# A change to a kernel

A Trainium2 kernel in Tile. Each change is traced through the code before it is run; then its result is given, and at the end why.

## The inputs

From the reference program:

~~~python
kernel_name = 'mk_gnn_preln_d1_gnn_r8_3a1a56'
_drawn_inputs = setup_inputs
def setup_inputs(seed: int=0):
    np.random.seed(seed)
    _w = jnp.asarray
    def _rec_inputs():
        import jax
        import jax.numpy as jnp
        _gk = jax.random.key(seed)
        x = -0.0009044 + 1 * jax.random.normal(jax.random.fold_in(_gk, 1), (12500, 32), jnp.float32)
        src = jax.random.randint(jax.random.fold_in(_gk, 2), (400000,), 0, 12500, jnp.int32)
        dst = jax.random.randint(jax.random.fold_in(_gk, 3), (400000,), 0, 12500, jnp.int32)
        _o = jnp.argsort(dst, stable=True)
        src = src[_o]
        dst = dst[_o]
        edge_attr_32 = 0.000196303 + 1.00016 * jax.random.normal(jax.random.fold_in(_gk, 11), (400000, 32), jnp.float32)
        return (x, src, dst, edge_attr_32)
    x, src, dst, edge_attr_32 = _rec_inputs()
    def _L0_gnn_setup():
        import jax, jax.numpy as jnp
        import numpy as np
        N_NODES = 6250
        N_EDGES = 100000
        X_DIM = 32
        E_DIM = 32
        HID = 64
        OUT = 32
        key = jax.random.key(seed)
        ks = jax.random.split(key, 6)
        x = jax.random.normal(ks[0], (N_NODES, X_DIM), dtype=jnp.float32)
        edge_index = jax.random.randint(ks[1], (2, N_EDGES), 0, N_NODES, dtype=jnp.int64)
        edge_attr = jax.random.normal(ks[2], (N_EDGES, E_DIM), dtype=jnp.float32)
        in_dim = 2 * X_DIM + E_DIM
        W1 = jax.random.normal(ks[3], (in_dim, HID), dtype=jnp.float32) * (1.0 / np.sqrt(in_dim))
        b1 = jnp.zeros((HID,), dtype=jnp.float32)
        W2 = jax.random.normal(ks[4], (HID, OUT), dtype=jnp.float32) * (1.0 / np.sqrt(HID))
        b2 = jnp.zeros((OUT,), dtype=jnp.float32)
        return {'x': x, 'edge_index': edge_index, 'edge_attr': edge_attr, 'W1': W1, 'b1': b1, 'W2': W2, 'b2': b2}
    _L0_gnn_all = _L0_gnn_setup()
    _L0_gnn_in = {k: v for k, v in _L0_gnn_all.items() if k in ('W1', 'b1', 'W2', 'b2')}
    del _L0_gnn_all
    return {'x': x, 'src': src, 'dst': dst, 'edge_attr_32': edge_attr_32, 'L0_gnn_W1': _L0_gnn_in['W1'], 'L0_gnn_b1': _L0_gnn_in['b1'], 'L0_gnn_W2': _L0_gnn_in['W2'], 'L0_gnn_b2': _L0_gnn_in['b2']}
def setup_inputs(seed=0):
    import zlib
    import numpy as np
    out = dict(_drawn_inputs(seed))
    spreads = {'L0_gnn_b1': (0.0, 0.1), 'L0_gnn_b2': (0.0, 0.1)}
    factors = {}
    for name, (base, spread) in spreads.items():
        noise = np.random.default_rng([zlib.crc32(name.encode()), seed]).standard_normal(out[name].shape)
        drawn = base * np.exp(spread * noise) if base else spread * noise
        out[name] = jnp.asarray(drawn.astype(out[name].dtype))
    for name, factor in factors.items():
        out[name] = (out[name] * factor).astype(out[name].dtype)
    return out
~~~

## The kernel

This version passes the check below. Parts that the changes do not touch are left out, as marked.

~~~python
from contextlib import ExitStack
import concourse.bass as bass
import concourse.tile as tile
from concourse import mybir
from concourse.masks import make_identity
from concourse._compat import with_exitstack
F32 = mybir.dt.float32
F32R = mybir.dt.float32r
F16 = mybir.dt.float16
BF16 = mybir.dt.bfloat16
I32 = mybir.dt.int32
AF = mybir.ActivationFunctionType
ALU = mybir.AluOpType
AX = mybir.AxisListType
DRAM = bass.MemoryType.DRAM
PSUM = bass.MemoryType.PSUM
SP = mybir.EngineType.SP
PE = mybir.EngineType.PE
DVE = mybir.EngineType.DVE
ACT = mybir.EngineType.Activation
POOL = mybir.EngineType.Pool
P = 128
N = 12500
E = 400000
D = 32
HID = 64
NT = 98
NP = P * NT
NS = 4
W = 32
ROWS = 24
SHIFT = 8
C = 512
J = C // P
K = C // D
HALF = K // 2
NCH = 196
S = NCH * C
SE = E // NS
TS = S // P
EP = NS * S
KEYS = 4
LOAD = 4
A1 = 7
A0 = NT // A1
MM = 4
MMC = range(2, NCH - 2)
MMX = [17 + 2 * (k * 83 // 34) for k in range(34)]
TILES = len(MMC) * MM
PLACES = TILES + len(MMX)
SLOTS = 48
PAD = 16
PAD_HOT = 24
PAD_ZERO = 32
SOME = 3
AHEAD = 4
BLOCK = 14
NB = NCH // BLOCK
FIRST = 16
LATE = NCH - 8
PIECE = 2 * A0
GP = 3
HELD = {0: (3, 'b1'), 2: (3, 'b2'), 4: (3, 'b3'), 6: (3, 'n0'), 8: (2, 'ht'), 10: (2, 'a1'), 12: (2, 'tr'), 14: (2, 'a2'), 16: (2, 'l2'), 18: (2, 'a3'), 20: (2, 'lv'), 22: (2, 'b0')}
SOON = {(3, 0): 'a0', (3, 6): 'a2', (4, 0): 'a3', (4, 6): 'b0', (5, 0): 'b1', (5, 6): 'b2'}
ROUND = 12582912.0
LOW = 1e30
BY_ACT = range(A1 - 3, A1)
BY_ACT_LATE = range(A1 - 5, A1)
ZERO = 392
WEIGHTS = 6 * HID + D + 2
EPS = 1e-5
def ap(t, offset, dims):
    return bass.AP(tensor=t.tensor, offset=t.offset + offset, ap=dims)
@with_exitstack
def gnn_kernel(ctx, tc, x, src, src_mm, src_x, src_t, dst, dst_ext, lo, lo_c, ends_b, edge_attr, weights, w1, w2, b2, out):
    nc = tc.nc
    const = ctx.enter_context(tc.tile_pool(name="const", bufs=1))
    dram = ctx.enter_context(tc.tile_pool(name="dram", bufs=1, space=DRAM))
    gathered = ctx.enter_context(tc.tile_pool(name="gathered", bufs=14))
    h_d = dram.tile([NP, D], F32, name="h_d")
    q_d = dram.tile([NP, HID], F32, name="q_d")
    pen_d = dram.tile([EP], BF16, name="pen_d")
    top_d = dram.tile([NP, D], F32, name="top_d")
    key_d = dram.tile([(TILES + len(MMX)) * P], F16, name="key_d")
    acc_d = dram.tile([NP, D], F32, name="acc_d")
    v_d = dram.tile([P, D], F32, name="v_d")
    src_i = const.tile([P, NCH, K], I32, name="src_i")
    nc.sync.dma_start(src_i[:, :MMC.start].rearrange("p c t -> p (c t)"), src[:, :MMC.start * K])
    xs = const.tile([P, NT, D], F32, name="xs")
    x_rows = x
    x_v = x.rearrange("(p t) f -> p t f", p=P)
    h_v = h_d.rearrange("(p t) f -> p t f", p=P)
    pieces = [slice(k, min(k + PIECE, NT)) for k in range(0, NT, PIECE)]
    nc.scalar.dma_start(xs[:, pieces[GP]], x_v[:, pieces[GP]])
    for k in range(GP):
        (nc.sync, nc.scalar)[k % 2].dma_start(xs[:, pieces[k]], x_v[:, pieces[k]])
    nc.sync.dma_start(src_i[:, MMC.start:].rearrange("p c t -> p (c t)"), src[:, MMC.start * K:])
    lo_i = const.tile([1, NCH, NS], I32, name="lo_i")
    nc.sync.dma_start(lo_i, lo_c.rearrange("(o c) s -> o c s", o=1))
    ident = const.tile([P, P], F32, name="ident")
    make_identity(nc, ident)
    counts = const.tile([P, W + A1 + A0], F32, name="counts")
    nc.gpsimd.iota(counts[:, :W], pattern=[[1, W]], base=1, channel_multiplier=0,
                   allow_small_or_imprecise_dtypes=True)
    nc.gpsimd.iota(counts[:, W:W + A1], pattern=[[1, A1]], base=0, channel_multiplier=A1,
                   allow_small_or_imprecise_dtypes=True)
    nc.gpsimd.iota(counts[:, W + A1:], pattern=[[1, A0]], base=0, channel_multiplier=0,
                   allow_small_or_imprecise_dtypes=True)
    below = const.tile([P, NCH // 2, 2], F32, name="below")
    key_n = const.tile([P, A1], F32, name="key_n")
    nc.gpsimd.iota(key_n, pattern=[[-1, A1]], base=0, channel_multiplier=-A1,
                   allow_small_or_imprecise_dtypes=True)
    hs = const.tile([P, 2, A1, D, A0], F32R, name="hs")
    start = const.tile([P, 2], F32, name="start")
    for s in range(NS):
        nc.gpsimd.iota(start[s * W:(s + 1) * W], pattern=[[-SHIFT, 2]], base=0, channel_multiplier=-1,
                       allow_small_or_imprecise_dtypes=True)
    place_k = const.tile([P, TILES + SLOTS], F32, name="place_k")[:, :PLACES]
    src_xi = const.tile([P, SLOTS], I32, name="src_xi")[:, :len(MMX)]
    nc.sync.dma_start(src_xi, src_x)
    wt = const.tile([P, WEIGHTS], F32, name="wt")
    nc.scalar.dma_start(wt, weights)
    wq = wt[:, 0:4 * HID]
    w1a = wt[:, 4 * HID:5 * HID]
    w1c = wt[:, 5 * HID:6 * HID]
    w2x = wt[:, 6 * HID:6 * HID + D]
    b2c = wt[:, WEIGHTS - 2:WEIGHTS - 1]
    b1c = wt[:, WEIGHTS - 1:WEIGHTS]
    ones_p = const.tile([P, P], F32, name="ones")
    nc.vector.memset(ones_p, 1.0)
    ones = ones_p[:, :1]
    lane = const.tile([P, 1], F32, name="lane")
    nc.gpsimd.iota(lane, pattern=[[0, 1]], base=0, channel_multiplier=1, allow_small_or_imprecise_dtypes=True)
    sound = const.tile([P, 1], F32, name="sound")
    eps = const.tile([P, 1], F32, name="eps")
    nc.vector.memset(eps, EPS)
    bad = const.tile([P, NB + 5, 2], F32, name="bad")
    nc.vector.memset(bad[:, NB:], 0.0)
    general_i = const.tile([1, 1], I32, name="general_i")
    late_lo = const.tile([P, NCH - 1 - LATE], F32, name="late_lo")
    def gather(c):
        n = min(K - MM * (c in MMC), (SE - c * C) // D) - (c in MMX)
        parts = []
        for k in range(0, n, SOME):
            parts.append(gathered.tile([P, SOME, D], F32, name="gh"))
            for i in range(min(SOME, n - k)):
                ins = nc.gpsimd.indirect_dma_start(
                    out=parts[-1][:, i, :], out_offset=None, in_=h_d[:, :],
                    in_offset=bass.IndirectOffsetOnAxis(ap=src_i[:, c, k + i:k + i + 1], axis=0))
                hold(c, k + i, ins)
        return parts
    if PAD:
        const.tile([P, PAD], F32, name="pad")
    early = ctx.enter_context(tc.tile_pool(name="early", bufs=2))
    raws = []
    def raw_gather(i):
        raws.append(early.tile([P, HALF, D], F32, name="xg", bufs=3))
        for k in range(HALF):
            nc.gpsimd.indirect_dma_start(
                out=raws[i][:, k, :], out_offset=None, in_=x[:, :],
                in_offset=bass.IndirectOffsetOnAxis(ap=src_i[:, i // 2, i % 2 * HALF + k:i % 2 * HALF + k + 1],
                                                    axis=0))
    for i in range(3):
        raw_gather(i)
    early_ps = ctx.enter_context(tc.tile_pool(name="early_ps", bufs=1, space=PSUM))
    ctx.enter_context(tc.manual_schedule(engines={SP, PE, DVE, ACT, POOL}))
    consts = early_ps.tile([P, C], F32, name="consts")[:, :W + A1 + A0]
# ... lines 168 to 175 left out
    def passes(iteration, name, ins):
        passed[iteration, name] = ins
    def hold(c, i, ins):
        at = HELD.get(i + c % 2 * (K - MM))
        if at and c // 2 - at[0] >= 0:
            waiting.append((ins, (c // 2 - at[0], at[1])))
        if (c, i) in SOON:
            waiting.append((ins, (0, SOON[c, i])))
    waiting = []
    hts = {}
    loaded_b, ats = {}, {}
    def group(out, of, last=None):
        nc.vector.tensor_scalar(out, of, 1.0 / A0, 0.5 / A0 - 0.5, op0=ALU.mult, op1=ALU.add)
        nc.vector.tensor_scalar(out, out, ROUND, None, op0=ALU.add)
        nc.vector.tensor_scalar(out if last is None else last, out, ROUND, None, op0=ALU.subtract)
    def places(start, stop):
        se = src_i[:, MMC.start + start:MMC.start + stop, K - MM:]
        pk = place_k[:, :len(MMC) * MM].rearrange("p (c m) -> p c m", m=MM)[:, start:stop]
        group(pk, se)
        nc.vector.scalar_tensor_tensor(pk, pk, -float(A0), se, op0=ALU.mult, op1=ALU.add)
    extras = {}
    def places_x():
        pk = place_k[:, TILES:]
        group(pk, src_xi)
        nc.vector.scalar_tensor_tensor(pk, pk, -float(A0), src_xi, op0=ALU.mult, op1=ALU.add)
    def load_key_x(c):
        if c in MMX:
            small = early.tile([P, P // 2 + A0], F32, name="kx", bufs=2)
            key = small[:, :P // 2].bitcast(F16)
            nc.scalar.dma_start(key, ap(key_d, (TILES + MMX.index(c)) * P, [[0, P], [1, P]]))
            extras[c] = key, small[:, P // 2:], []
    def one_hot_x(c):
        if c in MMX:
            key, mask, spaces = extras[c]
            for k in range(0, A1, 2):
                if k:
                    spaces.append(early.tile([P, HALF, D], F32R, name="xg", bufs=3).rearrange("p k d -> p (k d)"))
                else:
                    spaces.append(early.tile([P, ZERO], F32R, name="zero", bufs=1)[:, :2 * P])
# ... lines 215 to 220 left out
    def load_keys(c, queue=nc.scalar):
        if c in MMC and (c - MMC.start) % KEYS == 0:
            n = min(KEYS, MMC.stop - c)
            kb = early.tile([P, KEYS, MM * P], F16, name="kb", bufs=2)
            queue.dma_start(kb[:, :n], ap(key_d, (c - MMC.start) * MM * P,
                                           [[0, P], [MM * P, n], [1, MM * P]]))
            for k in range(n):
                keys[c + k] = kb[:, k]
    def hot_of(c):
        if PAD_HOT and not hots:
            early.tile([P, PAD_HOT], F32, name="pad_hot", bufs=1)
        if c not in hots:
            hots[c] = early.tile([P, A1, MM * P], F32R, name="hot", bufs=2)
        return hots[c]
    def one_hots(c, start, stop):
        if c not in MMC:
            return
        n = stop - start
        if n == 0:
            return
        nc.vector.tensor_tensor(hot_of(c)[:, start:stop], keys[c][:, None, :].to_broadcast([P, n, MM * P]),
                                key_ps[:, start:stop, None].to_broadcast([P, n, MM * P]), op=ALU.is_equal)
    def by_act(c):
        return BY_ACT_LATE if c >= NCH - 5 else BY_ACT
    def one_hots_act(c):
        if c not in MMC:
            return
        for k in by_act(c):
            away = early.tile([P, MM * P], F32, name="away", bufs=2)
            nc.scalar.activation(away, keys[c], AF.Square, bias=key_n[:, k:k + 1])
            nc.scalar.activation(hot_of(c)[:, k], away, AF.Relu, bias=ones, scale=-1.0)
    def mask_of(c):
        if c in MMC:
            masks[c] = early.tile([P, MM, A0], F32, name="mask", bufs=2)
            nc.vector.tensor_tensor(
                masks[c], place_ps[:, None, :].to_broadcast([P, MM, A0]),
                place_k[:, (c - MMC.start) * MM:(c - MMC.start + 1) * MM, None].to_broadcast([P, MM, A0]),
                op=ALU.is_equal)
    def tile(c, m):
        if c not in MMC or m == MM and c not in MMX:
            return
        if m == 0:
            mm_rows[c] = early.tile([P, MM, D], F32, name="gm", bufs=4)
        if m < MM:
            hot = [hots[c][:, k, m * P:(m + 1) * P] for k in range(A1)]
            mask, row = masks[c][:, m], mm_rows[c][:, m]
        else:
            _, mask, spaces = extras.pop(c)
            hot = [spaces[k // 2][:, k % 2 * P:(k % 2 + 1) * P] for k in range(A1)]
            row = gh[c][-1][:, SOME - 1]
        po = early_ps.tile([P, C], F32, name="pv", bufs=3)[:, :D * A0]
        for k in range(A1):
            for part in range(2):
                ins = nc.tensor.matmul(po, hot[k], hs[:, part, k].rearrange("p f a -> p (f a)"),
                                 start=(k == 0 and part == 0), stop=(k == A1 - 1 and part == 1))
        if m == 0 and c % 2 == 0:
            passes(c // 2 - 2, "n0", ins)
        passes(c // 2 - 1, "ab"[c % 2] + str(m), ins)
        of_group = po.rearrange("p (f a) -> p f a", a=A0)
        one = early.tile([P, D, A0], F32, name="one", bufs=2)
        nc.vector.tensor_tensor(one, of_group, mask[:, None, :].to_broadcast([P, D, A0]), op=ALU.mult)
        nc.vector.tensor_reduce(row, one, axis=AX.X, op=ALU.max)
    turned = set()
    def to_features(c, part):
# ... lines 285 to 287 left out
        if c not in hts:
            hts[c] = early.tile([P, K, D], F32, name="ht", bufs=4)
# ... lines 290 to 306 left out
    def load_block(b, queue=nc.scalar):
        edges = early.tile([P, 2, NS * BLOCK, J], I32, name="di")
        queue.dma_start(edges, dst[:, b])
        ends = early.tile([P, 2, NS * BLOCK], I32, name="ends")
        queue.dma_start(ends, ap(ends_b, b * 2 * NS * BLOCK, [[0, P], [NS * BLOCK, 2], [1, NS * BLOCK]]))
        loaded_b[b] = edges[:, 0], edges[:, 1], ends[:, 0], ends[:, 1]
    def make_block(b):
        di, dn, lo_b, hi_b = loaded_b.pop(b)
        at = ats[b] = early.tile([P, NS * BLOCK, J], F32, name="at")
        step = early.tile([P, NS * BLOCK, J], F32, name="step", bufs=1)
        wide = early.tile([P, NS * BLOCK], F32, name="wide", bufs=1)
        nc.vector.tensor_tensor(at, di, lo_b[:, :, None].to_broadcast([P, NS * BLOCK, J]), op=ALU.subtract)
        nc.vector.tensor_tensor(step, di, dn, op=ALU.is_gt)
        nc.vector.tensor_reduce(bad[:, b, 0:1], step, axis=AX.XY, op=ALU.max)
        nc.vector.tensor_tensor(step, di, dn, op=ALU.not_equal)
        nc.vector.scalar_tensor_tensor(at, at, 1.0, step, op0=ALU.add, op1=ALU.mult)
        nc.vector.tensor_tensor(wide, hi_b, lo_b, op=ALU.subtract)
        nc.vector.tensor_reduce(bad[:, b, 1:2], wide, axis=AX.X, op=ALU.max)
    with tc.tile_pool(name="nodes", bufs=1) as pool, tc.tile_pool(name="nodes_ps", bufs=2, space=PSUM) as ps:
        sp = pool.tile([P, TILES + len(MMX)], I32, name="sp")
        nc.scalar.dma_start(sp, src_mm)
        load_block(0, nc.sync)
        if PAD_ZERO:
            early.tile([P, PAD_ZERO], F32, name="pad_zero", bufs=1)
        zero = early.tile([P, ZERO], F32, name="zero", bufs=1)
        nc.vector.memset(zero, 0.0)
        h = pool.tile([P, NT, D], F32, name="h")
        sq = pool.tile([P, NT, D], F32, name="sq")
        lo_w = pool.tile([P, NCH], I32, name="lo_w")
        nc.scalar.dma_start(lo_w, ap(lo, 0, [[NCH, NS], [0, W], [1, NCH]]))
        shares = [(pool.tile([P, 2, PIECE], F32, name=f"st{k}"), r) for k, r in enumerate(pieces)]
        def total(out, of):
            nc.vector.tensor_reduce(out, of, axis=AX.X, op=ALU.add)
        def norm_1(st, sq, h, of):
            n = of.shape[1]
            total(st[:, 0, :n], of)
            nc.vector.scalar_tensor_tensor(h, st[:, 0, :n, None].to_broadcast([P, n, D]), -1.0 / D, of,
                                           op0=ALU.mult, op1=ALU.add)
            nc.scalar.activation(sq, h, AF.Square)
        def norm_2(st, sq):
            n = sq.shape[1]
            total(st[:, 1, :n], sq)
            nc.scalar.activation(st[:, 0, :n], st[:, 1, :n], AF.Sqrt, scale=1.0 / D, bias=eps)
        def norm_3(st, h):
            n = h.shape[1]
            nc.vector.reciprocal(st[:, 1, :n], st[:, 0, :n])
            nc.vector.scalar_tensor_tensor(h, h, 0.0, st[:, 1, :n, None].to_broadcast([P, n, D]),
                                           op0=ALU.max, op1=ALU.mult)
        raw_st, raw_sq = {}, {}
        def raw_1(i):
            raw_st[i] = early.tile([P, 2, HALF], F32, name="xt", bufs=2)
            if i // 2 not in hts:
                hts[i // 2] = early.tile([P, K, D], F32, name="ht", bufs=4)
            raw_sq[i] = hts[i // 2][:, i % 2 * HALF:(i % 2 + 1) * HALF]
            norm_1(raw_st[i], raw_sq[i], raws[i], raws[i])
        def raw_2(i):
            norm_2(raw_st[i], raw_sq[i])
        def raw_3(i):
            norm_3(raw_st[i], raws[i])
            nc.vector.transpose(raw_sq[i].rearrange("p k e -> p (k e)"),
                                raws[i].rearrange("p k f -> p (k f)"))
# ... lines 368 to 379 left out
        def q_transpose(i):
            fours = steps[i]
            rows = fours[0][1] * D
            hp = ps.tile([P, 4, P], F32, name="hp")
            for j, (k, n) in enumerate(fours):
                nc.tensor.transpose(hp[:n * D, j], h[:, k:k + n].rearrange("p t f -> p (t f)"), ident)
            hts_q.append(pool.tile([P, 4, P], F32, name="hq", bufs=2))
            nc.vector.tensor_copy(hts_q[i][:rows, :len(fours)], hp[:rows, :len(fours)])
        def q_multiply(i):
            fours = steps[i]
            qs = pool.tile([P, 16, HID], F32, name="qs", bufs=4)
            for j in range(0, len(fours), 2):
                two = fours[j:j + 2]
                pp = ps.tile([P, 8, HID], F32, name="pp", bufs=2)
                for m, (k, n) in enumerate(two):
                    nc.tensor.matmul(pp[:, 4 * m:4 * m + n].rearrange("p t o -> p (t o)"), hts_q[i][:n * D, j + m],
                                     wq[:n * D, :n * HID], start=True, stop=True)
                k, n = two[0][0] - fours[0][0], sum(n for _, n in two)
                nc.scalar.activation(qs[:, k:k + n], pp[:, :n], AF.Copy)
            k, n = fours[0][0], sum(n for _, n in fours)
            nc.sync.dma_start(q_v[:, k:k + n], qs[:, :n])
        def parts_of(k):
            r = pieces[k]
            g = slice(r.start // A0, r.stop // A0)
            return [h[:, r].rearrange("p (g a) f -> p g a f", a=A0)] + \
                [hs[:, part, g].rearrange("p g f a -> p g a f") for part in range(2)]
        def split_1(k):
            hr, h1, _ = parts_of(k)
            nc.scalar.activation(h1, hr, AF.Copy)
        def split_2(k):
            hr, h1, h2 = parts_of(k)
            nc.vector.tensor_tensor(h2, hr, h1, op=ALU.subtract)
        for k in range(2):
            split_1(k)
            q_transpose(k)
        key = pool.tile([P, TILES + len(MMX)], F32, name="key")
        key16 = pool.tile([P, TILES + len(MMX)], F16, name="key16")
        group(key, sp, key16)
        nc.sync.dma_start(key_d.rearrange("(p e) -> p e", p=P), key16)
        load_keys(MMC.start, nc.sync)
        de = pool.tile([P, EP // P + 1], I32, name="de")
        nc.sync.dma_start(de, ap(dst_ext, 0, [[EP // P, P], [1, EP // P + 1]]))
        for i in range(len(steps)):
            q_multiply(i)
            if i + 2 < len(steps):
                q_transpose(i + 2)
            if i < 5:
                (raw_2, raw_3, raw_1)[i % 3](i // 3 + i % 3 // 2)
            if i == 1:
                raw_gather(3)
            if i < len(pieces):
                split_2(i)
                if i + 2 < len(pieces):
                    split_1(i + 2)
        one_hots(2, 0, BY_ACT.start)
        one_hots_act(2)
        raw_1(2)
        places(0, FIRST)
        mask_of(2)
        raw_2(2)
        raw_3(2)
        nc.vector.tensor_tensor(late_lo, start[:, 0:1].to_broadcast([P, NCH - 1 - LATE]), lo_w[:, LATE:NCH - 1],
                                op=ALU.subtract)
        nc.vector.tensor_tensor(below, start[:, None, :].to_broadcast([P, NCH // 2, 2]), lo_w.rearrange("p (c x) -> p c x", x=2)[:, :, 0:1]
                                .to_broadcast([P, NCH // 2, 2]), op=ALU.subtract)
        pen = pool.tile([P, EP // P], BF16, name="pen")
        for k in range(0, EP // P, EP // P // 4):
            r = slice(k, k + EP // P // 4)
            nc.vector.tensor_tensor(pen[:, r], de[:, k + 1:k + 1 + EP // P // 4], de[:, r], op=ALU.not_equal)
            nc.scalar.activation(pen[:, r], pen[:, r], AF.Copy, scale=-LOW)
        nc.sync.dma_start(pen_d.rearrange("(p e) -> p e", p=P), pen)
    ea_v = edge_attr.rearrange("s f e -> (s f) e")
    with tc.tile_pool(name="edges", bufs=3) as pool, tc.tile_pool(name="edges_ps", bufs=1, space=PSUM) as ps:
        loaded = {}
        wide = {}
        windows = {}
        ofs = {}
        bases = {}
        banks = {}
        fetched = {}
        late_x = {}
        old = src_i[:, MMC.start:LATE - 4].rearrange("p c t -> p (c t)").bitcast(F32)
        late = {}
        edges = {}
        q_two = ap(q_d, 0, [[HID, NP - SHIFT], [SHIFT * HID, 2], [1, HID]])
        def load_edges(c):
            if c < NCH:
                n = min(LOAD, NCH - c) * C
                edges[c] = pool.tile([P, LOAD * C], F32, name="ea", bufs=2)
                nc.sync.dma_start(edges[c][:, :n], ea_v[:, c * C:c * C + n])
        def load_wide(t, of, c, n, queue):
            if c:
                queue.dma_start(t[:, :n], ap(of[0], of[1] + c * C, [[S, NS], [0, D], [1, n]]))
            else:
                for s in range(NS):
                    queue.dma_start(t[s * D:(s + 1) * D, :n], ap(of[0], of[1] + s * S, [[0, D], [1, n]]))
        def load(c, queue=nc.scalar):
            if c % LOAD == 0:
                n = min(LOAD, NCH - c) * C
                if c not in edges:
                    load_edges(c)
                ea = edges.pop(c)
                db = pool.tile([P, LOAD * C], I32, name="db", bufs=2)
                pb = pool.tile([P, LOAD * C], BF16, name="pb", bufs=2)
                if c:
                    load_wide(db, (dst_ext, 1), c, n, queue)
                    load_wide(pb, (pen_d, 0), c, n, queue)
                wide[c] = db, pb
                for k in range(c, min(c + LOAD, NCH)):
                    loaded[k] = [t[:, (k - c) * C:(k - c + 1) * C] for t in (ea, db, pb)]
            if c % 2 == 0:
                _, base = nc.values_load_multi_w_load_instructions(
                    lo_i[0:1, c:c + 2], engines=[SP], min_val=0, max_val=N,
                    skip_runtime_bounds_check_because="dst is a node, or N where the host pads")
                for k in range(2):
                    bases[c + k] = base[k * NS:(k + 1) * NS]
                fetched[c // 2] = pool.tile([P, 2, HID], F32, name="qf", bufs=3)
                for s in range(NS):
                    nc.sync.dma_start(fetched[c // 2][s * W:(s + 1) * W], q_two[bass.ds(bases[c][s], W)])
            windows[c] = bases.pop(c)
        def late_load(c, x, k):
            if c not in late_x:
                at = 2 * (NT - 64) * D + (c - LATE) // 2 * 4 * D
                late_x[c] = old[:, at:at + 4 * D].rearrange("p (i x f) -> p i x f", i=2, x=2)
            for i, t in enumerate((x_rows, h_d)[:1 + (c < NCH - 2)]):
                nc.sync.dma_start(late_x[c][k * W:(k + 1) * W, i, x, :], t[bass.ds(windows[c + x][k], W), :])
        def late_loads(c):
            for x in range(1 + (c < NCH - 2)):
                for k in range(NS):
                    late_load(c, x, k)
        def window_hots(c):
            if c < NCH - 2:
                of = ofs[c] = pool.tile([P, C], F32, name="of", bufs=2)
            else:
                if c == NCH - 2:
                    last_of.append(early.tile([P, KEYS, MM * P], F16, name="kb", bufs=2))
                of = ofs[c] = last_of[0][:, c % 2 * 2:c % 2 * 2 + 2].rearrange("p k e -> p (k e)").bitcast(F32)
            nc.scalar.activation(of, loaded[c][1], AF.Square, bias=below[:, c // 2, c % 2:c % 2 + 1])
            nc.scalar.activation(of, of, AF.Relu, bias=ones, scale=-1.0)
        last_of = []
        def lasts(c, last=None):
            if last is None:
                last = pool.tile([P, J, NS, W], F32R, name="last", bufs=2)
            at = ats[c // BLOCK].rearrange("p (s c) j -> p s c j", s=NS)[:, :, c % BLOCK].rearrange("p s j -> p j s")
            nc.vector.tensor_tensor(last, count_ps[:, None, None, :].to_broadcast([P, J, NS, W]),
                                    at[:, :, :, None].to_broadcast([P, J, NS, W]), op=ALU.is_equal)
            return last
        def blocks(c):
            return min(J, -(-(SE - c * C) // P))
        def add_b2(c, sm):
            n = blocks(c) * P
            sb = pool.tile([P, C], F32, name="sb", bufs=2)
            nc.scalar.activation(sb[:, :n], sm[:, :n], AF.Identity, bias=b2c)
            return sb
        def leave_1(c, sb):
            px = early_ps.tile([P, C], F32, name="pv", bufs=3).rearrange("p (j q) -> p j q", j=J)
            n = blocks(c)
            for j in range(n):
                passes(c // 2 + 1, "tr", nc.tensor.transpose(px[:, j, :], sb[:, j * P:(j + 1) * P], ident))
            so = pool.tile([P, J, 2, P], F32R, name="so", bufs=2)
            nc.scalar.activation(so[:, :n, 0], px[:, :n], AF.Copy)
            return so, px
        def leave_rest(c, so):
            n = blocks(c)
            nc.vector.tensor_tensor(so[0][:, :n, 1], so[1][:, :n], so[0][:, :n, 0].bitcast(F32), op=ALU.subtract)
        def leave_2(c, sos, last):
            n = 1 + (c < NCH - 2)
            pw = early_ps.tile([P, C], F32, name="pv", bufs=3)[:, :n * 2 * P]
            pw = pw.rearrange("p (x h q) -> p x h q", x=n, h=2)
            for x in range(2):
                for j in range(blocks(c + x)):
                    ins = nc.tensor.matmul(pw[:, x % n], last[x][:, j].rearrange("p s w -> p (s w)"),
                                           sos[x][0][:, j], start=(j == 0 and x < n),
                                           stop=(j == blocks(c + x) - 1 and x >= 2 - n))
            passes(c // 2 + 1, "lv", ins)
            wo = pool.tile([P, 2, P], F32, name="wo", bufs=2)
            if c < NCH - 6:
                nc.scalar.activation(wo, pw[:, :, 0], AF.Copy)
            else:
                nc.vector.tensor_copy(wo[:, :n], pw[:, :, 0])
            nc.vector.tensor_tensor(wo[:, :n], pw[:, :, 1], wo[:, :n], op=ALU.add)
            if c >= LATE:
                late[c] = wo
                return
            for x in range(2):
                base = windows.pop(c + x)
                for k in range(NS):
                    ins = nc.sync.dma_start(top_d[bass.ds(base[k], ROWS), :], wo[k * W:k * W + ROWS, x, k * D:(k + 1) * D])
                    if c == LATE - 2:
                        apart(ins, "stripes", before.get(k))
                        before[k] = ins
                        late_load(LATE, x, k)
        before = {}
        def apart(ins, group, after=None):
            tc.declare_no_dep(ins.ins, group=group, keep=[after.ins] if after is not None else [],
                              reason="the rows of two stripes, or of two late windows, are not the same")
            tc.add_to_no_dep_group(group, ins.ins)
        def late_rows_of(c):
            wo, n = late[c], 1 + (c < NCH - 2)
            late[c] = ow = late_x[c][:, n - 1]
            for k in range(NS):
                g = slice(k * W, (k + 1) * W)
                nc.vector.tensor_tensor(ow[g, :n], wo[g, :n, k * D:(k + 1) * D], ow[g, :n], op=ALU.max if n == 2 else ALU.add)
            if n == 2:
                nc.vector.tensor_tensor(ow, ow, late_x[c][:, 0], op=ALU.add)
            else:
                nc.vector.tensor_tensor(ow[:, 0], ow[:, 0], ew, op=ALU.max)
# ... lines 587 to 589 left out
        def rows_of(i, r, spaces):
            shares[i] = r, [t.rearrange("p (t f) -> p t f", f=D)[:, :r.stop - r.start] for t in spaces]
            for t, of in zip(shares[i][1], (top_v, h_v)):
                nc.sync.dma_start(t, of[:, r])
        def finish(i):
            r, (t, of_h) = shares.pop(i)
            nc.vector.tensor_tensor(t, t, of_h, op=ALU.max)
            nc.vector.tensor_tensor(t, t, xs[:, r], op=ALU.add)
            nc.sync.dma_start(out_v[:, r], t)
        def late_rows():
            k = NCH - 1 - LATE
            at = pool.tile([P, k], I32, name="late_i", bufs=1)
            nc.vector.tensor_scalar(at, late_lo, -1.0, None, op0=ALU.mult)
            to = pool.tile([P, k], I32, name="late_o", bufs=1)
            near = pool.tile([P, k], F32, name="near", bufs=1)
            other = pool.tile([P, k], F32, name="other", bufs=1)
            unsound = pool.tile([P, 1], F32, name="unsound", bufs=1)
# ... lines 607 to 612 left out
            nc.vector.tensor_scalar(near, near, sound, lane, op0=ALU.mult, op1=ALU.add)
            nc.vector.scalar_tensor_tensor(to, other, float(NP), near, op0=ALU.mult, op1=ALU.add)
            return at, to
        def rows_next(at):
            ew = pool.tile([P, D], F32, name="ew", bufs=1)
            nc.gpsimd.indirect_dma_start(
                out=ew, out_offset=None, in_=out[:, :],
                in_offset=bass.IndirectOffsetOnAxis(ap=at[:, NCH - 2 - LATE:], axis=0))
            return ew
        def late_out(c):
            ow = late.pop(c)
            for x in range(1 + (c < NCH - 2)):
                k = c - LATE + x
                nc.gpsimd.memset(idle, 0.0)
                apart(nc.gpsimd.indirect_dma_start(
                    out=out[:, :], out_offset=bass.IndirectOffsetOnAxis(ap=late_o[:, k:k + 1], axis=0),
                    in_=ow[:, x, :], in_offset=None, bounds_check=NP - 1, oob_is_err=False), "late")
        def into_ph(ph, pairs, start, stop):
            for s in range(NS):
                g = slice(s * D, (s + 1) * D)
                for x, (w, e) in enumerate(pairs):
                    ins = nc.tensor.matmul(ph[s][x * HID:(x + 1) * HID], w[g], e[g], start=start, stop=stop)
            return ins
        def edges_into(c):
            two = [ps.tile([P, 2, C], F32, name=f"ph{k}") for k in range(NS // 2)]
            ph = [two[s // 2][:, s % 2] for s in range(NS)]
            banks[c] = two
            passes(c // 2, "ea", into_ph(ph, [(w1c, loaded[c + x][0]) for x in range(2)], True, False))
            return ph
        def windows_into(c, ph):
            of = [ofs.pop(c + x) for x in range(2)]
            q = fetched.pop(c // 2)
            into_ph(ph, [(q[:, x], of[x]) for x in range(2)], False, False)
        def rows_into(c, ph):
            ht = [hts.pop(c + x).rearrange("p k e -> p (k e)") for x in range(2)]
            passes(c // 2, "ht", into_ph(ph, [(w1a, ht[x]) for x in range(2)], False, True))
        def relu(c):
            hid = []
            for of in banks.pop(c):
                two = pool.tile([P, 2, C], F32, name="hid", bufs=2)
                nc.scalar.activation(two, of, AF.Relu, bias=b1c)
                hid += [two[:, k] for k in range(2)]
            return hid
        def second_layer(c, hid):
            pv = [early_ps.tile([P, C], F32, name="pv", bufs=3) for x in range(2)]
            for s in range(NS):
                for x in range(2):
                    g = slice(x * HID, (x + 1) * HID)
                    ins = nc.tensor.matmul(pv[x][s * D:(s + 1) * D], w2x[g], hid[s][g], start=True, stop=True)
            passes(c // 2, "l2", ins)
            return pv
        def scan(c, pv, before):
            found = []
            for x in range(2):
                if found:
                    before = found[-1]
                found.append(pool.tile([P, C], F32, name="sm", bufs=2))
                n = blocks(c + x) * P
                nc.vector.tensor_tensor_scan(found[-1][:, :n], loaded.pop(c + x)[2][:, :n], pv[x][:, :n],
                                             -LOW if before is None else before[:, C - 1:C], op0=ALU.add, op1=ALU.max)
            return found
# ... lines 674 to 707 left out
        for c in range(0, NCH - 4, 2):
# ... lines 709 to 718 left out
            if c == LATE + 2:
                ea = pool.tile([P, LOAD * C], F32, name="ea", bufs=2)
# ... lines 721 to 743 left out
            if c:
                tile(a, 3)
                leave_2(c - 2, so, last)
                if c > LATE:
                    late_rows_of(c - 2)
            one_hots_act(a + 2)
            load_keys(a + KEYS)
            load_key_x(b + 2)
            if c:
                to_features(a, 3)
                to_features(a, J)
            if c == LATE + 2:
                finish(1)
            if c:
                tile(b, 0)
                to_features(b, 0)
            ph = edges_into(c + 2)
            last = [lasts(c + x) for x in range(2)]
            one_hots(a + 2, 0, 2)
            if c == LATE + 2:
                finish(2)
            if c:
                tile(b, 1)
            to_features(b, 1)
            one_hots(a + 2, 2, by_act(a + 2).start)
            mask_of(a + 2)
            one_hot_x(b)
            if c:
                tile(b, 2)
            to_features(b, 2)
            if c == LATE + 2:
                lasts_2 = early.tile([P, A1, MM * P], F32R, name="hot", bufs=2).rearrange("p k e -> p (k e)")
                lasts_2 = lasts_2[:, :4 * C].rearrange("p (x j s w) -> p x j s w", x=4, j=J, s=NS)
                lasts_2 = [lasts(a + x, lasts_2[:, x]) for x in range(4)]
            if c == 2 * AHEAD:
                places(FIRST, len(MMC))
                places_x()
            if (c + 4) % BLOCK == 0 and (c + 4) // BLOCK < NB:
                make_block((c + 4) // BLOCK)
            for k in range(a + 2, min(a + 4, NCH)):
                gh[k] = gather(k)
            for k in range(a, a + 2 if c < NCH - 6 else NCH):
                window_hots(k)
            if c == LATE:
                db = pool.tile([P, LOAD * C], I32, name="db", bufs=2).bitcast(F32)
                half, n = LOAD * C // 2, (NT - 64) * D
                rows_of(0, slice(0, 32), [db[:, :half], db[:, half:]])
                rows_of(2, slice(64, NT), [old[:, :n], old[:, n:2 * n]])
            if c:
                tile(b, 3)
            tile(b, MM)
            to_features(b, 3)
            to_features(b, J)
            windows_into(c + 2, ph)
            tile(a + 2, 0)
            if a + 2 < NCH - 2:
                to_features(a + 2, 0)
            if c == (NB - 1) * BLOCK + 2:
                bp = early_ps.tile([P, C], F32, name="pv", bufs=3)[:, 0:1]
                nc.tensor.matmul(bp, ones_p, worst, start=True, stop=True)
                nc.vector.tensor_copy(general_i, bp[0:1])
                nc.vector.tensor_scalar(sound, bp, 1.0, 1.0, op0=ALU.min, op1=ALU.subtract)
                late_i, late_o = late_rows()
            if c == (NB - 1) * BLOCK:
                nc.vector.tensor_scalar(bad[:, :NB, 1], bad[:, :NB, 1], float(ROWS), None, op0=ALU.is_ge)
                own = lo_i.rearrange("p (c x) s -> p c x s", x=2)
                half = NCH // 4
                for k in range(2):
                    r = slice(k * half, (k + 1) * half)
                    gap = early.tile([P, NS * BLOCK, J], F32, name="step", bufs=1).rearrange("p a b -> p (a b)")
                    gap = gap[0:1, :half * NS].rearrange("p (c s) -> p c s", s=NS)
                    nc.vector.tensor_tensor(gap, own[:, r, 1], own[:, r, 0], op=ALU.subtract)
                    nc.vector.tensor_scalar(gap, gap, float(SHIFT), None, op0=ALU.is_lt)
                    nc.vector.tensor_reduce(bad[0:1, NB + 3, k:k + 1], gap, axis=AX.XY, op=ALU.max)
                    n = half - k
                    nc.vector.tensor_tensor(gap[:, :n], own[:, r.start + 1:r.start + 1 + n, 0], own[:, r.start:r.start + n, 0],
                                            op=ALU.subtract)
                    nc.vector.tensor_scalar(gap[:, :n], gap[:, :n], float(SHIFT + W - 1), None, op0=ALU.is_gt)
                    nc.vector.tensor_reduce(bad[0:1, NB + 4, k:k + 1], gap[:, :n], axis=AX.XY, op=ALU.max)
                near = bad[0:1, NB:NB + 3].rearrange("p a b -> p (a b)")
                for k, of in enumerate(((NCH - 3, 0), (NCH - 2, LATE))):
                    nc.vector.tensor_tensor(near[:, k * (NS - 1):(k + 1) * (NS - 1)], lo_i[:, of[0], :NS - 1],
                                            lo_i[:, of[1], 1:], op=ALU.subtract)
                nc.vector.tensor_scalar(near, near, float(-W), None, op0=ALU.is_gt)
                worst = pool.tile([P, 1], F32, name="worst", bufs=1)
                nc.vector.tensor_reduce(worst, bad, axis=AX.XY, op=ALU.max)
        for ins, at in waiting:
            if at not in passed:
                continue
            tc.add_manual_dep(ins.ins, passed[at].ins.name,
                              mybir.DependencyInfo(mybir.DependencyClass.Sync, mybir.DependencyReason.DATA))
        c = NCH - 4
        idle = pool.tile([P, 1], F32, name="idle", bufs=1)
        nc.gpsimd.drain()
        ew = rows_next(late_i)
        late_out(LATE)
        rows_into(c, ph)
        hid = relu(c)
        so = [leave_1(c - 2 + x, sbs[x]) for x in range(2)]
        for x in range(2):
            for part in range(J + 1):
                to_features(c + 2 + x, part)
        for x in range(2):
            leave_rest(c - 2 + x, so[x])
        pv = second_layer(c, hid)
        ph = edges_into(c + 2)
        windows_into(c + 2, ph)
        rows_into(c + 2, ph)
        sms = scan(c, pv, sm)
        sbs = [add_b2(c, sms[0])]
        hid = relu(c + 2)
        sbs.append(add_b2(c + 1, sms[1]))
        leave_2(c - 2, so, last)
        late_rows_of(c - 2)
        late_out(c - 2)
        pv = second_layer(c + 2, hid)
        so = [leave_1(c + x, sbs[x]) for x in range(2)]
        sms = scan(c + 2, pv, sms[-1])
        for x in range(2):
            leave_rest(c + x, so[x])
        sbs = [add_b2(c + 2 + x, sms[x]) for x in range(2)]
        leave_2(c, so, lasts_2[:2])
        late_rows_of(c)
        late_out(c)
        so = [leave_1(c + 2 + x, sbs[x]) for x in range(2)]
        for x in range(2):
            leave_rest(c + 2 + x, so[x])
        leave_2(c + 2, so, lasts_2[2:])
        late_rows_of(c + 2)
        late_out(c + 2)
        flag = nc.values_load(general_i[0:1, 0:1], min_val=0, max_val=P)
    with tc.tile_pool(name="out", bufs=1) as pool:
        acc = pool.tile([P, NT, D], F32, name="acc")
        part = pool.tile([P, NT, D], F32, name="part")
        with tc.If(flag > 0):
            with tc.tile_pool(name="general", bufs=1) as gp, tc.tile_pool(name="general_ps", bufs=1, space=PSUM) as ps:
                acc_v = acc_d.rearrange("(p t) f -> p (t f)", p=P)
                nc.vector.memset(acc, 0.0)
                nc.sync.dma_start(acc_v, acc.rearrange("p t f -> p (t f)"))
                lower = gp.tile([P, P], F32, name="lower")
                nc.gpsimd.iota(lower, pattern=[[-1, P]], base=0, channel_multiplier=1,
                               allow_small_or_imprecise_dtypes=True)
                nc.vector.tensor_scalar(lower, lower, 0.0, None, op0=ALU.is_gt)
                w1f = gp.tile([3 * D, HID], F32, name="w1f")
                nc.sync.dma_start(w1f, w1)
                w2f = gp.tile([HID + 1, D], F32, name="w2f")
                nc.sync.dma_start(w2f[:HID], w2)
                nc.sync.dma_start(w2f[HID:], b2[None, :])
                hid = gp.tile([HID + 1, P], F32, name="hid1")
                nc.vector.memset(hid[HID:], 1.0)
                dst_t = dst_ext[1:1 + EP].rearrange("(s t p) -> s t p", s=NS, p=P)
                ea_t = edge_attr.rearrange("s f (t p) -> s t f p", p=P)
                with tc.For_i(0, TS, 1) as i:
                    for s in range(NS):
                        d_ap = dst_t[s, bass.ds(i, 1), :]
                        dc = gp.tile([P, 1], I32, name="dc")
                        dr = gp.tile([P, P], I32, name="dr")
                        sc = gp.tile([P, 1], I32, name="sc")
                        nc.sync.dma_start(dc, d_ap.rearrange("o p -> p o"))
                        nc.sync.dma_start(dr, d_ap.to_broadcast([P, P]))
                        nc.sync.dma_start(sc, src_t[s, bass.ds(i, 1), :].rearrange("o p -> p o"))
                        xg = gp.tile([P, 2 * D], F32, name="xg")
                        for k, idx in ((0, sc), (1, dc)):
                            nc.gpsimd.indirect_dma_start(
                                out=xg[:, k * D:(k + 1) * D], out_offset=None, in_=h_d[:, :],
                                in_offset=bass.IndirectOffsetOnAxis(ap=idx[:, :1], axis=0))
                        xt = gp.tile([3 * D, P], F32, name="xt")
                        nc.sync.dma_start(xt[2 * D:], ea_t[s, bass.ds(i, 1)].rearrange("o f p -> (o f) p"))
                        pg = ps.tile([2 * D, P], F32, name="pg")
                        nc.tensor.transpose(pg, xg, ident)
                        nc.vector.tensor_copy(xt[:2 * D], pg)
                        p1 = ps.tile([HID, P], F32, name="p1")
                        nc.tensor.matmul(p1, w1f, xt, start=True, stop=True)
                        nc.scalar.activation(hid[:HID], p1, AF.Relu, bias=b1c[:HID])
                        p2 = ps.tile([P, D], F32, name="p2")
                        nc.tensor.matmul(p2, hid, w2f, start=True, stop=True)
                        ve = gp.tile([P, D], F32, name="ve")
                        nc.vector.tensor_copy(ve, p2)
                        nc.sync.dma_start(v_d, ve)
                        sb = gp.tile([P, P, D], F32, name="sb")
                        nc.sync.dma_start(sb, v_d[None, :, :].to_broadcast([P, P, D]))
                        dcf = gp.tile([P, 1], F32, name="dcf")
                        nc.vector.tensor_copy(dcf, dc)
                        eq = gp.tile([P, P], F32, name="eq")
                        nc.vector.tensor_scalar(eq, dr, dcf, None, op0=ALU.is_equal)
                        nc.vector.tensor_tensor(sb, sb, eq[:, :, None].to_broadcast([P, P, D]), op=ALU.mult)
                        top = gp.tile([P, D], F32, name="top")
                        nc.vector.tensor_reduce(top, sb.rearrange("p j f -> p f j"), axis=AX.X, op=ALU.max)
                        nc.vector.tensor_tensor(eq, eq, lower, op=ALU.mult)
                        rep = gp.tile([P, 1], F32, name="rep")
                        nc.vector.tensor_reduce(rep, eq, axis=AX.X, op=ALU.max)
                        nc.vector.scalar_tensor_tensor(rep, rep, float(NP), dcf, op0=ALU.mult, op1=ALU.add)
                        to = gp.tile([P, 1], I32, name="to")
                        nc.vector.tensor_copy(to, rep)
                        old = gp.tile([P, D], F32, name="old")
                        nc.gpsimd.indirect_dma_start(
                            out=old, out_offset=None, in_=acc_d[:, :],
                            in_offset=bass.IndirectOffsetOnAxis(ap=dc[:, :1], axis=0))
                        nc.vector.tensor_tensor(top, top, old, op=ALU.max)
                        nc.gpsimd.indirect_dma_start(
                            out=acc_d[:, :], out_offset=bass.IndirectOffsetOnAxis(ap=to[:, :1], axis=0),
                            in_=top, in_offset=None, bounds_check=NP - 1, oob_is_err=False)
                nc.sync.dma_start(acc.rearrange("p t f -> p (t f)"), acc_v)
# ... lines 947 to 950 left out
def kernel(x, src, dst, edge_attr_32, L0_gnn_W1, L0_gnn_b1, L0_gnn_W2, L0_gnn_b2):
# ... lines 952 to 957 left out
    def stripes(a, fill):
        out = np.full((NS, S) + a.shape[1:], fill, a.dtype)
        out[:, :SE] = a.reshape((NS, SE) + a.shape[1:])
        return out
# ... lines 962 to 972 left out
    for a in range(4):
        g = slice(a * D, (a + 1) * D)
        wt[g, a * HID:(a + 1) * HID] = w1[D:2 * D]
        wt[g, 4 * HID:5 * HID] = w1[:D]
        wt[g, 5 * HID:6 * HID] = w1[2 * D:]
        wt[g, WEIGHTS - 2] = np.asarray(L0_gnn_b2)
    for a in range(2):
        g = slice(a * HID, (a + 1) * HID)
        wt[g, 6 * HID:6 * HID + D] = w2
        wt[g, WEIGHTS - 1] = np.asarray(L0_gnn_b1)
    arrays = {
# ... lines 984 to 1002 left out
    args = [
        nc.dram_tensor(f"in_{name}", a.shape, mybir.dt.from_np(a.dtype), kind="ExternalInput").ap()
        for name, a in arrays.items()
    ]
    args.append(nc.dram_tensor("out_0", (NP, D), F32, kind="ExternalOutput").ap())
# ... lines 1008 to 1012 left out
~~~

## The check

Each version is built for the chip and then run in the instruction-level simulator with its race detector on. The run must end, and the outputs must be finite and agree with the reference within bounds. A version can fail by a data race, a semaphore race, a deadlock, NaN or inf, wrong values, a read of memory that it has not written, or a refusal by the build. The simulator fills memory that was never written with NaN and refuses most reads of bytes that still belong to an earlier tile. Tile gives a tile its slot at its first write; tiles of one tag take their slots in the order in which the code first writes them, while other ready work may be reordered; a deadlock over slots is found when the kernel is built.

## Change 1, to the kernel above

~~~diff
--- before.py
+++ after.py
@@ -28,7 +28,8 @@
 NP = P * NT
 NS = 4
 W = 32
-ROWS = 24
+ROWS = 23
+NEAR = 31
 SHIFT = 8
 C = 512
 J = C // P
@@ -457,6 +458,9 @@
         bases = {}
         banks = {}
         fetched = {}
+        q_bufs = [pool.tile([P, 2, HID], F32, name=f"qf{k}", bufs=1) for k in range(3)]
+        for of in q_bufs:
+            nc.vector.memset(of, 0.0)
         late_x = {}
         old = src_i[:, MMC.start:LATE - 4].rearrange("p c t -> p (c t)").bitcast(F32)
         late = {}
@@ -493,9 +497,9 @@
                     skip_runtime_bounds_check_because="dst is a node, or N where the host pads")
                 for k in range(2):
                     bases[c + k] = base[k * NS:(k + 1) * NS]
-                fetched[c // 2] = pool.tile([P, 2, HID], F32, name="qf", bufs=3)
+                fetched[c // 2] = q_bufs[c // 2 % 3]
                 for s in range(NS):
-                    nc.sync.dma_start(fetched[c // 2][s * W:(s + 1) * W], q_two[bass.ds(bases[c][s], W)])
+                    nc.sync.dma_start(fetched[c // 2][s * W:s * W + NEAR], q_two[bass.ds(bases[c][s], NEAR)])
             windows[c] = bases.pop(c)
         def late_load(c, x, k):
             if c not in late_x:
@@ -818,7 +822,7 @@
                     n = half - k
                     nc.vector.tensor_tensor(gap[:, :n], own[:, r.start + 1:r.start + 1 + n, 0], own[:, r.start:r.start + n, 0],
                                             op=ALU.subtract)
-                    nc.vector.tensor_scalar(gap[:, :n], gap[:, :n], float(SHIFT + W - 1), None, op0=ALU.is_gt)
+                    nc.vector.tensor_scalar(gap[:, :n], gap[:, :n], float(SHIFT + NEAR - 1), None, op0=ALU.is_gt)
                     nc.vector.tensor_reduce(bad[0:1, NB + 4, k:k + 1], gap[:, :n], axis=AX.XY, op=ALU.max)
                 near = bad[0:1, NB:NB + 3].rearrange("p a b -> p (a b)")
                 for k, of in enumerate(((NCH - 3, 0), (NCH - 2, LATE))):
~~~

### Trace

1. The hunks.
- Hunk 1: `ROWS` 24 to 23; new `NEAR = 31`. `ROWS` is used in the `top_d` store of `leave_2` and in the `is_ge` test on `bad[:, :NB, 1]`.
- Hunk 2: three SBUF tiles `qf0`, `qf1`, `qf2` of shape [128, 2, 64] F32, `bufs=1`, each cleared by `nc.vector.memset`.
- Hunk 3: `fetched[c // 2]` becomes `q_bufs[c // 2 % 3]`; each stripe DMA fills 31 partitions instead of 32.
- Hunk 4: the limit on the base-to-base gap goes from `SHIFT + W - 1` = 39 to `SHIFT + NEAR - 1` = 38.

2. Space and legality. Each tile is 2 × 64 × 4 = 512 bytes per partition, three give 1536, the same as the old tag `qf` with `bufs=3`. An F32 memset to SBUF on VectorE is a legal operand. The DMA takes partitions from dim 0: 0–30, 32–62, 64–94, 96–126, against a source [31, 2, 64]; the shapes match and the source reads one row fewer than before. The Trainium skill, "DMA: Bandwidth & Descriptors", says the engine count is the largest k ≤ 16 dividing both slowest dims; 31 gives k = 1, with 62 runs of 256 bytes, far below the limit of 65,535 descriptors. Slower, still complete.

3. Unwritten bytes in `q`. `windows_into` reads `q[:, x][g]` with `g = slice(s * D, (s + 1) * D)`, all 32 partitions. Who writes partitions 31, 63, 95, 127? The memset, under the same tile name, before the first `load`; no DMA touches them later, so they stay 0.0 and no NaN enters the matmul.

4. Reuse. `load(0)` takes qf0, `load(2)` qf1, `load(4)` qf2, `load(6)` qf0 again, `load(194)` 97 % 3 = qf1. Does the DMA of pair p + 3 precede, in code order, the read of pair p? Trip c calls `windows_into(c + 2)`, pair c/2 + 1. The `load` calls are left out. The old tag had three slots, each freed only after that matmul, and the ring of three has the same period; that the `load` calls come in the right code order is likely, but the old slots do not show it. The write after read is on one tile and is tracked by Tile. The memsets are new on DVE under `manual_schedule`, after the `pen` operations; they wait for pool space, as the old first DMA did, and on nothing later in DVE order.

5. Values from `NEAR`. `below[s*32 + w, c//2, x] = -w - 8x - lo(pair)`, so `of` is 1 where dst = lo + w + 8x, and `q_two` row lo + w, column x, is `q_d[lo + w + 8x]`. With row 31 zero, chunk x = 0 covers offsets 0–30 and x = 1 covers 8–38. A chunk's last dst is at most the next pair's base, so gap ≤ 38 suffices, and hunk 4 sets exactly 38. For x = 0, `wide < ROWS` keeps offsets ≤ 22. Edges per node average 400000 / 12500 = 32; a pair holds 1024 edges, about 32 nodes with deviation near 1, so 39 is about seven deviations off.

6. `ROWS` and the flag. A chunk of 512 edges spans about 16 nodes, deviation near 0.7; for a chunk of that length `wide >= 23` is far out. Padded columns of the last chunk keep the same treatment unless their width is exactly 23. If the flag did rise, `tc.If(flag > 0)` runs the general path.

7. `ROWS` and coverage of `top_d`. The store writes rows base … base + 22 from `wo[k*W : k*W + 23]`. `lasts` puts a run end at window row dst − lo ≤ `wide` ≤ 22, so every real value is stored. `rows_of` reads all of `top_v`, rows 0–12543; is a row now left unwritten? Between chunks the bases step about 16, under 23. The windows end at chunk `LATE - 1` = 187: its base is near 187 × 16 = 2992 of about 3125 nodes per stripe, so even 24 rows ended near 3016. About 110 rows per stripe, plus rows 12500–12543, were never covered by these stores. They must be written elsewhere; `zero` of width `ZERO` = 392 is one eighth of NT × D = 3136, which fits a fill of `top_d`. That fill is in left-out lines. The row lost, base + 23, adjoins that same uncovered range. Chunk 188's late window covers its base (about base(187) + 16) plus 32 rows, which likely includes it.

8. Ordering of the stores. The `apart(ins, "stripes", ...)` claim is that different stripes' rows differ; shorter windows shrink the footprints. Overlapping windows of one stripe keep their order through tracked writes to `top_d`, untouched by the diff.

9. Weighing. No fault follows from the printed lines. The riskiest new access is the matmul read of partitions 31, 63, 95, 127 of `q_bufs`, closed by `nc.vector.memset(of, 0.0)` for being written and by `float(SHIFT + NEAR - 1)` for its value. Remaining risk lies in the unprinted `load` placement and a possible ordering cycle under the manual schedule. The forecast is a pass.

Verdict before the run: it passes the check (chance of passing: 85 in 100).

### Result

The version passed the check. It also gave the right result on a Trainium2 chip.

## Why change 1 passed

A near version read memory that it had not written, or went out of bounds:

~~~text
RuntimeError: Attempt to read data for sbuf tensor qf_1061 (id: 137) accessed memory that's potentially conflicting with
  - qf_497 (line 497, id: 72)
~~~

From that version to this one:

~~~diff
--- before.py
+++ after.py
@@ -459,4 +459,7 @@
         banks = {}
         fetched = {}
+        q_bufs = [pool.tile([P, 2, HID], F32, name=f"qf{k}", bufs=1) for k in range(3)]
+        for of in q_bufs:
+            nc.vector.memset(of, 0.0)
         late_x = {}
         old = src_i[:, MMC.start:LATE - 4].rearrange("p c t -> p (c t)").bitcast(F32)
@@ -495,7 +498,5 @@
                 for k in range(2):
                     bases[c + k] = base[k * NS:(k + 1) * NS]
-                fetched[c // 2] = pool.tile([P, 2, HID], F32, name="qf", bufs=3)
-                if c < 6:
-                    nc.vector.memset(fetched[c // 2], 0.0)
+                fetched[c // 2] = q_bufs[c // 2 % 3]
                 for s in range(NS):
                     nc.sync.dma_start(fetched[c // 2][s * W:s * W + NEAR], q_two[bass.ds(bases[c][s], NEAR)])
~~~

The change shortens each window load to `NEAR` = 31 rows, `fetched[c // 2][s * W:s * W + NEAR]`, while `into_ph` still reads `w[g]` over `slice(s * D, (s + 1) * D)`, 32 partitions per stripe. No DMA writes partitions 31, 63, 95 and 127. The version holds because `q_bufs` are three lasting tiles, each cleared by `nc.vector.memset(of, 0.0)` and reused through `q_bufs[c // 2 % 3]`, so those partitions are written under the name that is read.

The near version took a fresh `pool.tile([P, 2, HID], F32, name="qf", bufs=3)` for every pair and cleared it only `if c < 6`, that is for c = 0, 2, 4. From the fourth pair on, a new tile takes over a slot whose four skipped partitions an earlier tile wrote last. The message shows a read of `qf_1061` conflicting with `qf_497`; likely the tile of c = 6 against one of the three cleared tiles, read by the matmul of `windows_into`. The deciding rule is the simulator's, seen in the message: most reads, through a later tile, of bytes that still belong to an earlier one are refused. The kernel before the change had the same `tile` line, protected by DMAs of all `W` = 32 rows. On a chip those bytes would likely still hold zeros (not run).

The trace in hindsight. Step 3 decided it: partitions 31, 63, 95 and 127 are written by the memset "under the same tile name", the condition that the near version breaks. Step 5 closed the values: offsets 8 to 38 against the limit 8 + 31 − 1 = 38. Step 4 rested on the left-out `load` calls and step 7 on a guessed fill of `top_d` in left-out lines. The pass settles both for these inputs, the overwriting only if the flag stayed at zero: no pair is overwritten before its read, no ordering cycle arises under the manual schedule, and `rows_of` meets no unwritten row. It does not show whether the flag stayed at zero, which step 6 estimated.

To carry over. When a load is shortened so that it fills only part of a tile that a matmul reads whole, check that the skipped partitions are written under the tile that is read. A memset on the first tiles of a rotating tag does not cover the later tiles that take over their slots; lasting tiles cleared once do.
